# A change to a kernel

A Trainium2 kernel in raw Bass. Each change is traced through the code before it is run; then its result is given, and at the end why.

## The kernel

This version passes the check below. Parts that the changes do not touch are left out, as marked.

~~~python
from contextlib import ExitStack
import concourse.bass as bass
from concourse import mybir
F32 = mybir.dt.float32
BF16 = mybir.dt.bfloat16
F8 = mybir.dt.float8e4
I32 = mybir.dt.int32
ALU = mybir.AluOpType
ACT = mybir.ActivationFunctionType
X = mybir.AxisListType.X
P = 128
D = 32
G = 62
EC = P * G
HB = 98
NP = HB * P
BG = 14
# ... lines 18 to 21 left out
REC = D + 1
WIN = 256
YA = D + 1
# ... lines 25 to 32 left out
WHOLE = (P - 1) // 16 * 16
# ... lines 34 to 36 left out
        self.turn, self.slot = turn, slot
# ... lines 38 to 41 left out
        self.turn, self.place = turn, place
# ... lines 43 to 52 left out
        self.hs = slice(self.h0, self.h0 + self.n)
        self.across = slice(self.h0 * P, (self.h0 + self.n) * P)
    def ahead(self, k):
        past, place = divmod(self.place + k, self.per_turn)
# ... lines 57 to 64 left out
def build_program(nc, x, src, dst, edge_attr, edge_weight, eps, w1, b1, w2, b2, w_lin, w_src, w_tgt,
                  gate_bias, out):
    N = x.shape[0]
    E = src.shape[0]
    L = eps.shape[0]
    NCH = -(-E // EC)
# ... lines 71 to 76 left out
    NT = NP + 2 * P
    QUADS = E // (QUAD * TILE)
    TILES = QUAD * QUADS
    REST = N - (P - 1) * HB
# ... lines 81 to 86 left out
    w_dram = nc.dram_tensor("slot_weight", (NCH, P, HB), F32, kind="Internal").ap()
    x2p_dram = nc.dram_tensor("x2_parts", (NT, 3 * D), BF16, kind="Internal").ap()
# ... lines 89 to 92 left out
    with ExitStack() as ctx:
        def sb(name, shape, dt=F32, scope=ctx):
# ... lines 95 to 97 left out
        banks = ctx.enter_context(nc.psum_tensor("banks", [P, 8, BANK], F32))
        ident = sb("ident", [P, P])
        ident_bf = sb("ident_bf", [P, P], BF16)
        ones = sb("ones", [P, P])
        stack = sb("stack", [P, D])
# ... lines 103 to 106 left out
        eps_col = sb("eps_col", [P, 1])
# ... lines 108 to 110 left out
        xs = sb("xs", [P, HB, D])
        lodl = sb("lodl", [P, NCH, 2 * HB], BF16)
        stat = sb("stat", [P, HB])
# ... lines 114 to 126 left out
        earlier = sb("earlier", [P, G, P], BF16, sort)
# ... lines 128 to 151 left out
        before = sb("before", [P, 2, 31, HB, 2], BF16, sort)
# ... lines 153 to 156 left out
        parts = sb("parts", [P, HB, 3, D], BF16, mid)
        agg = sb("agg", [P, NT], F32, mid)
# ... lines 159 to 170 left out
        agg3 = sb("agg3", [P, NT], F32, late)
        w_all = sb("w_all", [P, NCH, HB], F32, late)
        parts3 = sb("parts3", [P, HB, 3, YA], BF16, late)
# ... lines 174 to 187 left out
        dis = sb("dis", [P, HB], F32, late)
# ... lines 189 to 232 left out
        rooms = (room01, room01, room23, room23)
        grid = banks[:, :, :].rearrange("p c n -> p (c n)")[:, 0:HB * D].rearrange("p (b f) -> p b f", f=D)
# ... lines 235 to 238 left out
        far_p = far(5, WIN, 1)
# ... lines 240 to 245 stand in the diff
            sem("lows_made"), sem("lows_turned"), sem("base_made"), sem("base_spread"))
# ... lines 247 to 265 left out
        added = {q: sem(f"added{q}") for q in (0, 1, 3)}
# ... lines 267 to 276 left out
        weights_in, pass_kept = sem("weights_in"), hot_t_made[3]
        turned = {q: sem(f"turned{q}") for q in (0, 1, 3)}
        params_cleared = {q: sem(f"params_cleared{q}") for q in (1, 2)}
        params_in = {q: sem(f"params_in{q}") for q in (1, 2)}
        tabled = sem("tabled")
        inner_made = {q: sem(f"inner_made{q}") for q in (1, 2)}
        inner_turned = {q: sem(f"inner_turned{q}") for q in (1, 2)}
        inner_copied = {q: sem(f"inner_copied{q}") for q in (1, 2)}
        hidden, rectified = sem("hidden"), sem("rectified")
        projected = {q: sem(f"projected{q}") for q in (1, 2)}
        evacuated = {q: sem(f"evacuated{q}") for q in (1, 2)}
        centred = [sem(f"centred{q}") for q in range(4)]
        rooted = [sem(f"rooted{q}") for q in range(4)]
        ready = [sem(f"ready{q}") for q in range(4)]
        stored = [sem(f"stored{q}") for q in range(4)]
# ... lines 292 to 313 left out
        def chunks(eng, first=0):
# ... lines 315 to 350 left out
        def node_view(table, cols):
            return table[0:NP, cols].rearrange("(l h) f -> l h f", h=HB)
# ... lines 353 to 357 left out
        def _(sp):
# ... lines 359 to 424 left out
            def load_params(layer):
                room = rooms[layer]
                if layer == 1:
                    sp.wait_ge(params_cleared[1], 2)
                    for q in range(4):
                        d = slice(q * D, (q + 1) * D)
                        sp.dma_start(room.w1_row[d, d], w1[last_layer, :, :]).then_inc(params_in[1], 16)
                        sp.dma_start(room.w2_row[d, d], w2[last_layer, :, :]).then_inc(params_in[1], 16)
                        sp.dma_start(room.b1_col[d, :], b1[last_layer, :].rearrange("(n a) -> n a", a=1)
                                     ).then_inc(params_in[1], 16)
                    sp.dma_start(room.b2_all, b2[last_layer:last_layer + 1, :].to_broadcast([P, D])
                                 ).then_inc(params_in[1], 16)
                    sp.dma_start(room.scale, row(eps)[:, last_layer:last_layer + 1].to_broadcast([P, 1])
                                 ).then_inc(params_in[1], 16)
                if layer == 2:
                    sp.wait_ge(params_cleared[2], 1)
                    for q in range(4):
                        d = slice(q * D, (q + 1) * D)
                        sp.dma_start(room.wt[d, 0, d], w_lin).then_inc(params_in[2], 16)
                    sp.dma_start(room.vec_src, row(w_src).to_broadcast([P, D])).then_inc(params_in[2], 16)
# ... lines 445 to 457 stand in the diff
                             .rearrange("c h r -> c (h r)").to_broadcast([P, BG * P])
# ... lines 459 to 462 left out
            def load_far(blk):
                sp.dma_start(dl_bc[:, blk.across],
# ... lines 465 to 476 left out
            def load_chunk(chunk, par):
                base = window_base(sp, chunk + 1)
                with nc.allow_non_contiguous_dma(reason="rows of four"):
                    sp.dma_start(b_win[:, par, :, :], bp_dram[bass.ds(base, WIN), :].rearrange(
                        "(a p) f -> p a f", p=P)).then_inc(chunk_in[1][par], 16)
            def fast():
# ... lines 483 to 494 stand in the diff
                for k in range(BPC):
                    load_dl(nth(k))
                for blk, more in by_pass():
# ... lines 498 to 500 left out
                    if more >= RING:
# ... lines 502 to 508 stand in the diff
                sp.wait_ge(near_out, 16 * BLOCKS)
# ... lines 510 to 537 left out
            def general():
                for layer in range(4):
                    sp.dma_start(z_dram.rearrange("(p a) q -> p a q", p=P),
                                 zeros[:, 0:REC].unsqueeze(1).to_broadcast([P, NT // P, REC])).then_inc(z_zeroed, 16)
                    load_tiles(layer)
                    sp.wait_ge(tiles_done, layer + 1)
                    sp.dma_start(rooms[layer].hs, node_view(z_dram, slice(0, D))).then_inc(z_back, 16)
                    if layer == 2:
                        with nc.allow_non_contiguous_dma(reason="one word per node"):
                            sp.dma_start(deg[:, :].unsqueeze(2), node_view(z_dram, slice(D, D + 1))
# ... lines 548 to 554 stand in the diff
                    if layer == 2:
                        sp.dma_start(node_view(y_dram, slice(0, D)), room23.hs).then_inc(stored[2], 16)
                        with nc.allow_non_contiguous_dma(reason="one word per node"):
                            sp.dma_start(node_view(y_dram, slice(D, D + 1)), room23.a.unsqueeze(2)
                                         ).then_inc(stored[2], 16)
                            sp.dma_start(node_view(y_dram, slice(D + 1, D + 2)), room23.b.unsqueeze(2)
                                         ).then_inc(stored[2], 16)
                        sp.wait_ge(stored[2], 48)
# ... lines 563 to 565 left out
        def _(pool):
            pool.memset(ident[:, :], 0.0).then_inc(made, 1)
# ... lines 568 to 611 left out
            def fast():
# ... lines 613 to 618 left out
            def general():
# ... lines 620 to 623 left out
                for layer in range(4):
                    table = general_tables[layer]
                    cols = table.shape[1]
                    half, past = layer // 2, 16 * QUADS * (layer % 2)
                    if layer:
                        pool.wait_ge(stored[layer - 1], 48 if layer == 3 else 16)
                    pool.wait_ge(z_zeroed, 16 * (layer + 1))
                    with pool.Fori(0, QUADS) as t:
                        wait_alone(pool, ends_in[layer], 32 * t + 32)
                        for j in range(QUAD):
# ... lines 634 to 644 left out
                            pool.indirect_dma_start(
                                out=z_dram, out_offset=bass.IndirectOffsetOnAxis(ap=gen.target, axis=0),
                                in_=gen.totals, in_offset=None, compute_op=ALU.add).then_inc(tile_out[half][j], 16)
                            wait_alone(pool, tile_out[half][j], 16 * t + (past + 16))
# ... lines 649 to 656 stand in the diff
            v.memset(src_n[96:P, NCH - 1, :], 1 << 21)
            dve.drain().then_inc(cleared, 1)
            v.memset(zeros[:, :], 0.0)
            v.memset(xs[:, :, :], 0.0)
            dve.drain().then_inc(cleared, 1)
            v.memset(eps_col[:, :], EPS)
            v.memset(windows[:, :], NP)
# ... lines 664 to 759 left out
            def split(parts_of, rest):
                for q in range(3):
                    v.tensor_copy(parts_of(q), rest)
                    dve.drain()
# ... lines 764 to 793 stand in the diff
                    v.tensor_scalar(dis[:, :], deg[:, :], 1.0, None, ALU.max)
                    dve.drain().then_inc(deg_made, 1)
                    dve.sem_inc(inner_made[2], 1)
                    dve.wait_ge(deg_rooted, 1)
# ... lines 798 to 860 stand in the diff
                ids = lodl[:, bass.ds(blk.chunk, 1), HB + blk.h0:HB + blk.h0 + blk.n].rearrange(
                    "p c (a t) -> p (c a) t", t=2)
                steps = iota_d[:, :, :] if q == 3 else far_d
                v.tensor_tensor(hot[:, blk.slot, 0:half], ids.unsqueeze(2).to_broadcast([P, half, WIN, 2]),
                                steps.unsqueeze(1).to_broadcast([P, half, WIN, 2]), ALU.is_equal
                                ).then_inc(hot_d_made[q], 1)
            def make_hot_t(q, blk):
# ... lines 868 to 872 left out
                v.tensor_tensor(by_two(hot_t[:, blk.slot, 0:blk.n * P]), by_two(lo_bc[:, blk.across]),
                                far_p.to_broadcast([P, blk.n * P // 2, 2]), ALU.is_equal).then_inc(hot_t_made[q], 1)
# ... lines 875 to 987 left out
            def sum_gated():
# ... lines 989 to 1023 left out
                dve.drain().then_inc(added[3], 1)
            def fast():
# ... lines 1026 to 1029 left out
                v.tensor_copy(room01.hs, xs[:, :, :])
                v.memset(agg[:, :], 0.0)
                dve.drain()
# ... lines 1033 to 1045 stand in the diff
                    dve.wait_ge(rows_out[slot], 16 * (TURNS + 1))
                dve.wait_ge(x_in, 32)
# ... lines 1048 to 1050 left out
                for layer in range(4):
                    half, past = layer // 2, 16 * QUADS * (layer % 2)
                    key = 0 if layer == 2 else 1
                    with dve.Fori(0, QUADS) as t:
                        for j in range(QUAD):
# ... lines 1056 to 1085 left out
                            if layer == 3:
# ... lines 1087 to 1090 left out
                                v.tensor_scalar(gen.msg[:, 0:D], gen.got[:, 0:D], gen.logit, None, ALU.mult)
                            dve.drain().then_inc(same_made, 1)
                            dve.wait_ge(tile_sum, number + 1)
                            v.tensor_copy(gen.totals, banks[0:TILE, 1, 0:REC])
# ... lines 1095 to 1101 stand in the diff
            s = nc.scalar
# ... lines 1103 to 1129 left out
            def copy_moved(c):
# ... lines 1131 to 1134 left out
                act.wait_ge(rows_out[c.slot], 16 * c.turn + 16)
                s.copy(rows_now[:, c.slot, :], banks[0:HB, 6, 0:2 * P]).then_inc(rows_copied, 1)
# ... lines 1137 to 1141 left out
            for c, last in chunks(act):
                if not last:
                    copy_prefixes(Chunk(c.turn + c.slot, 1 - c.slot))
# ... lines 1145 to 1153 stand in the diff
                def copy_rows(g):
                    act.wait_ge(inner_turned[layer], g + 1)
# ... lines 1156 to 1179 stand in the diff
                              .rearrange("c h r -> c (h r)").to_broadcast([P, blk.n * P])
# ... lines 1181 to 1259 left out
                    make_gate(blk)
# ... lines 1261 to 1276 stand in the diff
                        with act.Fori(0, TILES) as t:
                            act.wait_ge(gate_in, t + 1)
                            s.activation(gen.logit, gen.logit, ACT.Sigmoid).then_inc(gate_out, 1)
                    nodes(layer)
            fast_or_general(act, fast, general)
        @block.tensor
        def _(pe):
# ... lines 1284 to 1290 left out
            t.transpose(banks[0:NCH, 6, P:2 * P], high[:, :], ident[:, :]).then_inc(lows_turned, 1)
# ... lines 1292 to 1297 left out
            def count_before(c):
                pe.wait_ge(hot_h_made, c.number + 1)
                for g in range(G):
                    mm = t.matmul(banks[:, 0, 0:HB], band[:, P - 1 - g:2 * P - 1 - g], group_of(hot_h[:, c.slot], g),
                                  start=(g == 0), stop=(g == G - 1))
                mm.then_inc(grouped, 1)
                for k in range(FILLS):
# ... lines 1305 to 1307 left out
                    for j in range(4 if k < FILLS - 1 else 2):
                        g = 4 * k + j
                        sums = banks[:, 1 + k % 4, j * HB:(j + 1) * HB]
                        t.matmul(sums, below[:, :], group_of(hot_h[:, c.slot], g), start=True, stop=False)
                        mm = t.matmul(sums, earlier[:, g, :], in_group[:, :], start=False, stop=True)
                    mm.then_inc(prefixed, 1)
            def move(c):
                pe.wait_ge(moved_made, c.number + 1)
                for g in range(G):
                    mm = t.matmul(banks[:, 5, 0:2 * HB].rearrange("p (q h) -> p q h", q=2), group_of(hot_r, g),
                                  moved[:, :, g // 2, :, g % 2], start=(g == 0), stop=(g == G - 1))
                mm.then_inc(moved_done, 1)
                pe.wait_ge(lodl_made, c.number + 1)
                pe.wait_ge(rows_copied, c.number + 1)
                for q in (0, 1):
                    mm = t.matmul(banks[0:HB, 6, q * P:(q + 1) * P],
                                  lodl[:, bass.ds(c.number, 1), q * HB:(q + 1) * HB].rearrange("p c h -> p (c h)"),
                                  ident_bf[:, :], start=True, stop=True)
                mm.then_inc(rows_turned, 1)
            count_before(Chunk(0, 0))
            for c, last in chunks(pe):
                if not last:
                    count_before(Chunk(c.turn + c.slot, 1 - c.slot))
                move(c)
            pe.wait_ge(worst_made, 1)
# ... lines 1333 to 1357 stand in the diff
                    if layer == 1:
                        pe.wait_ge(rectified, g + 1)
                    if g >= 4:
# ... lines 1361 to 1384 stand in the diff
                         ).then_inc(summed[q], 2)
            def slots_of(blk, g):
                return slice(g * P, (g + 1) * P)
            def kept_of(blk, g):
                return slice((blk.h0 + g) * P, (blk.h0 + g + 1) * P)
            def sum_block(q, blk, rows, hot):
                pe.wait_ge(hot_d_made[q], blk.number + 1)
                if blk.b == 0:
                    pe.wait_ge(added[q], blk.chunk + 1)
                for g in range(blk.n):
                    mm = t.matmul(banks[0:3 * D, 6 + blk.par, 0:WIN], rows[:, g, :],
                                  hot[:, blk.slot, g // 2, :, g % 2], start=(blk.b == 0 and g == 0),
                                  stop=(blk.b == blk.per_chunk - 1 and g == blk.n - 1))
                mm.then_inc(summed[q], 1)
            def sum_sources():
                def gather(blk):
                    pe.wait_ge(hot_t_made[0], blk.number + 1)
                    for g in range(blk.n):
                        mm = t.matmul(banks[:, 2 * blk.slot + g // 5, 3 * D * (g % 5):3 * D * (g % 5 + 1)],
# ... lines 1404 to 1414 left out
            def sum_edges():
                def gather(blk):
                    pe.wait_ge(hot_t_made[1], blk.number + 1)
                    for g in range(BG):
                        for q in range(3):
                            mm = t.matmul(banks[:, blk.slot, D * g:D * g + D], hot_t[:, blk.slot, slots_of(blk, g)],
# ... lines 1421 to 1474 left out
            def sum_gated():
                def gather(blk):
# ... lines 1477 to 1479 left out
                    for g in range(BG):
# ... lines 1481 to 1484 left out
                        for k in (0, 1):
                            mm = t.matmul(banks[:, blk.third, at + YA:at + 36], hot_far[:, blk.b, k, slots_of(blk, g)],
                                          b_win[:, blk.par, k, 0:3], start=(k == 0), stop=(k == 1))
                    mm.then_inc(gathered[3], 1)
# ... lines 1489 to 1497 left out
            def fast():
# ... lines 1499 to 1517 stand in the diff
                        number = i + TILES * layer
                        pe.wait_ge(keys_made, number + 1)
                        t.matmul(banks[0:TILE, 0, 0:TILE], gen.wide, ident[0:TILE, 0:TILE], start=True, stop=True
                                 ).then_inc(keys_turned, 1)
                        pe.wait_ge(same_made, number + 1)
# ... lines 1523 to 1529 stand in the diff
def kernel(**inputs):
# ... lines 1531 to 1538 left out
        args.append(nc.dram_tensor(name, a.shape, mybir.dt.from_np(a.dtype), kind="ExternalInput").ap())
# ... lines 1540 to 1544 left out
~~~

## The check

Each version is built for the chip and then run in the instruction-level simulator with its race detector on. The run must end, and the outputs must be finite and agree with the reference within bounds. A version can fail by a data race, a semaphore race, a deadlock, NaN or inf, wrong values, a read of memory that it has not written, or a refusal by the build. The simulator fills memory that was never written with NaN and refuses most reads of bytes that still belong to an earlier tile.

## Change 1, to the kernel above

~~~diff
--- before.py
+++ after.py
@@ -240,6 +240,27 @@
         far_h, far_r = far(7, 0, HB), far(7, HB, P)
         far_lo, far_dl = far(7, HB + P, G // 2), far(7, HB + P + G // 2, G // 2)
         groups = [range(h, min(h + 4, HB)) for h in range(0, HB, 4)]
+        thirds, quarters = ((0, 32), (32, 64), (64, HB)), ((0, 24), (24, 48), (48, 72), (72, HB))
+        pieces = (thirds, quarters, thirds, thirds)
+        def groups_of(layer, k):
+            first, end = pieces[layer][k]
+            return range(first // 4, (end + 3) // 4)
+        def sums_at(layer, k):
+            first, end = pieces[layer][k]
+            if layer != 1:
+                return grid[:, first:end, :]
+            return banks[:, 2 * (k % 2):2 * (k % 2) + 2, :].rearrange("p c n -> p (c n)")[
+                :, 0:(end - first) * D].rearrange("p (b f) -> p b f", f=D)
+        def inner_at(layer, g):
+            if layer == 1:
+                return banks[:, 4, g % 2 * P:g % 2 * P + P]
+            return banks[:, g % 2, 0:P]
+        def hidden_at(g):
+            return banks[:, 5, g % 2 * P:g % 2 * P + P]
+        def projected_at(layer, g):
+            if layer == 1:
+                return banks[:, 6 + g % 2, g % 4 // 2 * P:g % 4 // 2 * P + P]
+            return banks[:, 4 + g % 4, 0:P]
         made, numbered, src_in, dst_in, x_in, cleared = (sem("made"), sem("numbered"), sem("src_in"), sem("dst_in"),
                                                          sem("x_in"), sem("cleared"))
         lows_made, lows_turned, base_made, base_spread = (
@@ -445,13 +466,19 @@
                     sp.dma_start(room.vec_tgt, row(w_tgt).to_broadcast([P, D])).then_inc(params_in[2], 16)
                     sp.dma_start(room.bias, row(gate_bias).to_broadcast([P, 1])).then_inc(params_in[2], 16)
             def store_out():
-                sp.wait_ge(ready[3], 1)
-                for first, end in ((0, WHOLE), (WHOLE, P - 1)):
-                    sp.dma_start(out[first * HB:end * HB, :].rearrange("(l h) f -> l h f", h=HB), xs[first:end, :, :]
-                                 ).then_inc(stored[3], 16)
-                sp.dma_start(out[(P - 1) * HB:N, :].rearrange("(l h) f -> l h f", h=REST), xs[P - 1:P, 0:REST, :]
-                             ).then_inc(stored[3], 16)
-                sp.wait_ge(stored[3], 48)
+                stores = 0
+                for k, (a, b) in enumerate(pieces[3]):
+                    sp.wait_ge(ready[3], k + 1)
+                    for first, end in ((0, WHOLE), (WHOLE, P - 1)):
+                        sp.dma_start(out[first * HB:end * HB, :].rearrange("(l h) f -> l h f", h=HB)[:, a:b, :],
+                                     xs[first:end, a:b, :]).then_inc(stored[3], 16)
+                        stores += 16
+                    if a < REST:
+                        end = min(b, REST)
+                        sp.dma_start(out[(P - 1) * HB + a:(P - 1) * HB + end, :].rearrange("(l h) f -> l h f", h=end - a),
+                                     xs[P - 1:P, a:end, :]).then_inc(stored[3], 16)
+                        stores += 16
+                sp.wait_ge(stored[3], stores)
             def load_dl(blk):
                 sp.dma_start(dl_bc[:, room_of(blk)],
                              row_dram[blk.chunk:blk.chunk + 1, 1, blk.h0:blk.h0 + BG, :]
@@ -483,12 +510,14 @@
                 load_params(1)
                 for slot in (0, 1):
                     sp.wait_ge(w_out[slot], 16 * (TURNS + 1))
-                sp.wait_ge(turned[1], 1)
-                sp.dma_start(w_all[:, :, :], w_dram.rearrange("c p h -> p c h")).then_inc(weights_in, 16)
-                sp.wait_ge(ready[1], 1)
-                sp.dma_start(node_view(x2p_dram, slice(0, 3 * D)), parts[:, :, :, :].rearrange("p h q f -> p h (q f)")
-                             ).then_inc(stored[1], 16)
-                sp.wait_ge(stored[1], 16)
+                for k, (first, end) in enumerate(pieces[1]):
+                    if k == 2:
+                        sp.wait_ge(turned[1], len(pieces[1]))
+                        sp.dma_start(w_all[:, :, :], w_dram.rearrange("c p h -> p c h")).then_inc(weights_in, 16)
+                    sp.wait_ge(ready[1], k + 1)
+                    sp.dma_start(node_view(x2p_dram, slice(0, 3 * D))[:, first:end, :],
+                                 parts[:, first:end, :, :].rearrange("p h q f -> p h (q f)")).then_inc(stored[1], 16)
+                sp.wait_ge(stored[1], 16 * len(pieces[1]))
                 first = Block(0, 0)
                 for k in range(RING):
                     load_window(nth(k))
@@ -502,7 +531,7 @@
                         load_window(nth(blk.number + RING))
                     store_far(blk)
                 load_params(2)
-                sp.wait_ge(ready[2], 1)
+                sp.wait_ge(ready[2], len(pieces[2]))
                 with nc.allow_non_contiguous_dma(reason="rows of four"):
                     sp.dma_start(node_view(bp_dram, slice(0, 4)), room23.b_parts).then_inc(stored[2], 16)
                 sp.wait_ge(stored[2], 16)
@@ -548,7 +577,7 @@
                                          ).then_inc(z_back, 16)
                     load_params(layer)
                     if layer < 3:
-                        sp.wait_ge(ready[layer], 1)
+                        sp.wait_ge(ready[layer], len(pieces[layer]))
                     if layer < 2:
                         sp.dma_start(node_view(t_dram, slice(0, D)), xs[:, :, :]).then_inc(stored[layer], 16)
                         sp.wait_ge(stored[layer], 16)
@@ -649,8 +678,8 @@
                         pool.sem_inc(quads_done, 1)
                     pool.sem_inc(tiles_done, 1)
             fast_or_general(pool, fast, general)
-        across = lambda v: v.unsqueeze(2).to_broadcast([P, HB, D])
-        along = lambda v: v.unsqueeze(1).to_broadcast([P, HB, D])
+        across = lambda v: v.unsqueeze(2).to_broadcast([P, v.shape[1], D])
+        along = lambda v, n: v.unsqueeze(1).to_broadcast([P, n, D])
         @block.vector
         def _(dve):
             v = nc.vector
@@ -764,30 +793,93 @@
                     if q < 2:
                         v.tensor_tensor(rest, rest, parts_of(q), ALU.subtract)
                         dve.drain()
-            def nodes(layer, sums, fast):
-                room = rooms[layer]
+            def nodes(layer, fast):
+                room, cuts = rooms[layer], pieces[layer]
+                def sums_of(k):
+                    if not fast:
+                        return room.hs[:, cuts[k][0]:cuts[k][1], :]
+                    dve.wait_ge(turned[layer], k + 1)
+                    return sums_at(layer, k)
+                def centre(k):
+                    a, b = cuts[k]
+                    rows, temp, means = xs[:, a:b, :], room.tmp[:, a:b, :], stat[:, a:b]
+                    dve.drain()
+                    v.tensor_reduce(means, rows, X, ALU.add)
+                    dve.drain()
+                    v.tensor_scalar(means, means, 1.0 / D, None, ALU.mult)
+                    dve.drain()
+                    v.tensor_tensor(rows, rows, across(means), ALU.subtract)
+                    dve.drain()
+                    v.tensor_tensor(temp, rows, rows, ALU.mult)
+                    dve.drain()
+                    v.tensor_reduce(means, temp, X, ALU.add).then_inc(centred[layer], 1)
+                def scale(k):
+                    a, b = cuts[k]
+                    rows, roots = xs[:, a:b, :], stat[:, a:b]
+                    dve.wait_ge(rooted[layer], k + 1)
+                    v.reciprocal(roots, roots)
+                    dve.drain()
+                    v.tensor_tensor(rows, rows, across(roots), ALU.mult)
+                    dve.drain()
+                    if layer < 2 and fast:
+                        v.tensor_copy(room.hs[:, a:b, :], rows)
+                        dve.drain()
+                        split(lambda q: parts[:, a:b, q, :], room.hs[:, a:b, :])
+                    if layer == 2:
+                        temp = room.tmp[:, a:b, :]
+                        if k == 0:
+                            dve.wait_ge(params_in[2], 16 * 7)
+                        v.tensor_tensor(temp, rows, along(room.vec_src, b - a), ALU.mult)
+                        dve.drain()
+                        v.tensor_reduce(room.a[:, a:b], temp, X, ALU.add)
+                        dve.drain()
+                        v.tensor_tensor(temp, rows, along(room.vec_tgt, b - a), ALU.mult)
+                        v.tensor_tensor(room.hs[:, a:b, :], rows, across(dis[:, a:b]), ALU.mult)
+                        dve.drain()
+                        v.tensor_reduce(room.b[:, a:b], temp, X, ALU.add)
+                        if fast:
+                            split(lambda q: parts3[:, a:b, q, 0:D], room.hs[:, a:b, :])
+                        if k == len(cuts) - 1:
+                            dve.drain()
+                            v.tensor_scalar(room.b, room.b, room.bias, None, ALU.add)
+                            dve.drain()
+                            if fast:
+                                v.tensor_copy(room.b_left, room.b)
+                                v.memset(room.b_parts, 0.0)
+                                dve.drain()
+                                split(lambda q: parts3[:, :, q, D], room.a)
+                                split(lambda q: room.b_parts[:, :, q], room.b_left)
+                    dve.drain().then_inc(ready[layer], 1)
+                def add_inner(k):
+                    a, b = cuts[k]
+                    v.scalar_tensor_tensor(out=room.hs[:, a:b, :], in0=xs[:, a:b, :], scalar=room.scale, in1=sums_of(k),
+                                           op0=ALU.mult, op1=ALU.add)
+                    dve.drain().then_inc(inner_made[1], 1)
                 if layer == 1:
                     v.memset(room.w1_row, 0.0).then_inc(params_cleared[1], 1)
                     v.memset(room.w2_row, 0.0).then_inc(params_cleared[1], 1)
                     dve.wait_ge(tabled, 1)
                     v.tensor_copy(room.wt.rearrange("f a g -> f (a g)"), banks[:, 7, 0:2 * P]).then_inc(tabled, 1)
                     v.tensor_scalar(room.scale, room.scale, 1.0, None, ALU.add)
-                    if fast:
-                        dve.wait_ge(turned[1], 1)
                     dve.drain()
-                    v.scalar_tensor_tensor(out=room.hs, in0=xs[:, :, :], scalar=room.scale, in1=sums,
-                                           op0=ALU.mult, op1=ALU.add)
-                    dve.drain().then_inc(inner_made[1], 1)
-                    for g, blocks in enumerate(groups):
-                        dve.wait_ge(projected[1], g + 1)
-                        n = len(blocks)
-                        v.tensor_tensor(room.hs[:, blocks[0]:blocks[0] + n, :],
-                                        room.b2_all.unsqueeze(1).to_broadcast([P, n, D]),
-                                        banks[:, 4 + g % 4, 0:n * D].rearrange("p (b f) -> p b f", f=D), ALU.add
-                                        ).then_inc(evacuated[1], 1)
-                    dve.drain()
-                    v.scalar_tensor_tensor(out=xs[:, :, :], in0=room.hs, scalar=0.0, in1=xs[:, :, :],
-                                           op0=ALU.max, op1=ALU.add)
+                    add_inner(0)
+                    add_inner(1)
+                    for k, (a, b) in enumerate(cuts):
+                        for g in groups_of(1, k):
+                            dve.wait_ge(projected[1], g + 1)
+                            blocks = groups[g]
+                            n = len(blocks)
+                            v.tensor_tensor(room.hs[:, blocks[0]:blocks[0] + n, :],
+                                            room.b2_all.unsqueeze(1).to_broadcast([P, n, D]),
+                                            projected_at(1, g)[:, 0:n * D].rearrange("p (b f) -> p b f", f=D), ALU.add
+                                            ).then_inc(evacuated[1], 1)
+                        dve.drain()
+                        v.scalar_tensor_tensor(out=xs[:, a:b, :], in0=room.hs[:, a:b, :], scalar=0.0,
+                                               in1=xs[:, a:b, :], op0=ALU.max, op1=ALU.add)
+                        centre(k)
+                        scale(k)
+                        if k + 2 < len(cuts):
+                            add_inner(k + 2)
                 if layer == 2:
                     v.memset(room.wt, 0.0).then_inc(params_cleared[2], 1)
                     v.tensor_scalar(stat[:, :], deg[:, :], 1.0, None, ALU.min)
@@ -798,63 +890,31 @@
                     v.reciprocal(dis[:, :], dis[:, :])
                     dve.drain()
                     v.tensor_tensor(dis[:, :], dis[:, :], stat[:, :], ALU.mult)
-                    for g, blocks in enumerate(groups):
-                        dve.wait_ge(projected[2], g + 1)
-                        rows = xs[:, blocks[0]:blocks[-1] + 1, :]
-                        v.tensor_tensor(rows, rows, banks[:, 4 + g % 4, 0:len(blocks) * D].rearrange(
-                            "p (b f) -> p b f", f=D), ALU.add).then_inc(evacuated[2], 1)
-                if layer == 3:
-                    if fast:
-                        dve.wait_ge(turned[3], 1)
-                    v.tensor_tensor(room.hs, across(dis[:, :]), sums, ALU.mult)
                     dve.drain()
-                    v.tensor_tensor(xs[:, :, :], xs[:, :, :], room.hs, ALU.add)
-                if layer == 0:
-                    if fast:
-                        dve.wait_ge(turned[0], 1)
-                    v.tensor_tensor(xs[:, :, :], xs[:, :, :], sums, ALU.add)
-                dve.drain()
-                v.tensor_reduce(stat[:, :], xs[:, :, :], X, ALU.add)
-                dve.drain()
-                v.tensor_scalar(stat[:, :], stat[:, :], 1.0 / D, None, ALU.mult)
-                dve.drain()
-                v.tensor_tensor(xs[:, :, :], xs[:, :, :], across(stat[:, :]), ALU.subtract)
-                dve.drain()
-                v.tensor_tensor(room.tmp, xs[:, :, :], xs[:, :, :], ALU.mult)
-                dve.drain()
-                v.tensor_reduce(stat[:, :], room.tmp, X, ALU.add).then_inc(centred[layer], 1)
-                dve.wait_ge(rooted[layer], 1)
-                v.reciprocal(stat[:, :], stat[:, :])
-                dve.drain()
-                v.tensor_tensor(xs[:, :, :], xs[:, :, :], across(stat[:, :]), ALU.mult)
-                dve.drain()
-                if layer < 2 and fast:
-                    v.tensor_copy(room.hs, xs[:, :, :])
-                    if layer == 0:
-                        v.memset(agg[:, :], 0.0)
-                    dve.drain()
-                    split(lambda q: parts[:, :, q, :], room.hs)
-                if layer == 2:
-                    dve.wait_ge(params_in[2], 16 * 7)
-                    v.tensor_tensor(room.tmp, xs[:, :, :], along(room.vec_src), ALU.mult)
-                    dve.drain()
-                    v.tensor_reduce(room.a, room.tmp, X, ALU.add)
-                    dve.drain()
-                    v.tensor_tensor(room.tmp, xs[:, :, :], along(room.vec_tgt), ALU.mult)
-                    v.tensor_tensor(room.hs, xs[:, :, :], across(dis[:, :]), ALU.mult)
-                    dve.drain()
-                    v.tensor_reduce(room.b, room.tmp, X, ALU.add)
-                    dve.drain()
-                    v.tensor_scalar(room.b, room.b, room.bias, None, ALU.add)
-                    dve.drain()
-                    if fast:
-                        v.tensor_copy(room.b_left, room.b)
-                        v.memset(room.b_parts, 0.0)
-                        dve.drain()
-                        split(lambda q: parts3[:, :, q, 0:D], room.hs)
-                        split(lambda q: parts3[:, :, q, D], room.a)
-                        split(lambda q: room.b_parts[:, :, q], room.b_left)
-                dve.drain().then_inc(ready[layer], 1)
+                    for k in range(len(cuts)):
+                        for g in groups_of(2, k):
+                            dve.wait_ge(projected[2], g + 1)
+                            rows = xs[:, groups[g][0]:groups[g][-1] + 1, :]
+                            v.tensor_tensor(rows, rows, projected_at(2, g)[:, 0:len(groups[g]) * D].rearrange(
+                                "p (b f) -> p b f", f=D), ALU.add).then_inc(evacuated[2], 1)
+                        centre(k)
+                        if k:
+                            scale(k - 1)
+                    scale(len(cuts) - 1)
+                if layer in (0, 3):
+                    for k, (a, b) in enumerate(cuts):
+                        sums = sums_of(k)
+                        if layer == 3:
+                            v.tensor_tensor(room.hs[:, a:b, :], across(dis[:, a:b]), sums, ALU.mult)
+                            dve.drain()
+                            sums = room.hs[:, a:b, :]
+                        v.tensor_tensor(xs[:, a:b, :], xs[:, a:b, :], sums, ALU.add)
+                        centre(k)
+                        if layer == 0 and fast and k == len(cuts) - 1:
+                            v.memset(agg[:, :], 0.0)
+                        if k:
+                            scale(k - 1)
+                    scale(len(cuts) - 1)
             def make_hot_d(q, blk, hot):
                 dve.wait_ge(summed[q], blk.number + 1)
                 half = blk.n // 2
@@ -1033,13 +1093,13 @@
                 split(lambda q: parts[:, :, q, :], room01.hs)
                 dve.drain().then_inc(parts_made, 1)
                 sum_sources()
-                nodes(0, grid, True)
+                nodes(0, True)
                 sum_edges()
-                nodes(1, grid, True)
+                nodes(1, True)
                 sum_targets()
-                nodes(2, rooms[2].hs, True)
+                nodes(2, True)
                 sum_gated()
-                nodes(3, grid, True)
+                nodes(3, True)
             def general():
                 dve.wait_ge(moved_done, NCH + 1)
                 for slot in (0, 1):
@@ -1095,7 +1155,7 @@
                             dve.drain().then_inc(totals_made, 1)
                     back += 32 if layer == 2 else 16
                     dve.wait_ge(z_back, back)
-                    nodes(layer, rooms[layer].hs, False)
+                    nodes(layer, False)
             fast_or_general(dve, fast, general)
         @block.scalar
         def _(act):
@@ -1145,9 +1205,10 @@
                 copy_moved(c)
             for slot in (0, 1):
                 act.wait_ge(rows_out[slot], 16 * (TURNS + 1))
-            def root(layer):
-                act.wait_ge(centred[layer], 1)
-                s.activation(stat[:, :], stat[:, :], ACT.Sqrt, bias=eps_col[:, :], scale=1.0 / D
+            def root(layer, k):
+                a, b = pieces[layer][k]
+                act.wait_ge(centred[layer], k + 1)
+                s.activation(stat[:, a:b], stat[:, a:b], ACT.Sqrt, bias=eps_col[:, :], scale=1.0 / D
                              ).then_inc(rooted[layer], 1)
             def nodes(layer):
                 room = rooms[layer]
@@ -1156,24 +1217,33 @@
                     if layer == 2 and g >= 2:
                         act.wait_ge(projected[2], g - 1)
                     m = len(groups[g]) * D
-                    s.copy(room.inner[0:m, g % 2, :], banks[0:m, g % 2, 0:P]).then_inc(inner_copied[layer], 1)
+                    s.copy(room.inner[0:m, g % 2, :], inner_at(layer, g)[0:m, :]).then_inc(inner_copied[layer], 1)
                 if layer == 2:
                     act.wait_ge(deg_made, 1)
                     s.activation(dis[:, :], dis[:, :], ACT.Sqrt).then_inc(deg_rooted, 1)
-                    for g in range(len(groups)):
-                        copy_rows(g)
+                    for k in range(len(pieces[2])):
+                        for g in groups_of(2, k):
+                            copy_rows(g)
+                        if k:
+                            root(2, k - 1)
+                    root(2, len(pieces[2]) - 1)
                 if layer == 1:
-                    copy_rows(0)
-                    for g in range(len(groups)):
-                        if g + 1 < len(groups):
-                            copy_rows(g + 1)
-                        act.wait_ge(hidden, g + 1)
-                        if g >= 2:
-                            act.wait_ge(projected[1], g - 1)
-                        m = len(groups[g]) * D
-                        s.activation(room.inner2[0:m, g % 2, :], banks[0:m, 2 + g % 2, 0:P], ACT.Relu,
-                                     bias=room.b1_col[0:m, :]).then_inc(rectified, 1)
-                root(layer)
+                    for k in range(len(pieces[1])):
+                        some = groups_of(1, k)
+                        copy_rows(some[0])
+                        for g in some:
+                            if g + 1 in some:
+                                copy_rows(g + 1)
+                            act.wait_ge(hidden, g + 1)
+                            if g >= 2:
+                                act.wait_ge(projected[1], g - 1)
+                            m = len(groups[g]) * D
+                            s.activation(room.inner2[0:m, g % 2, :], hidden_at(g)[0:m, :], ACT.Relu,
+                                         bias=room.b1_col[0:m, :]).then_inc(rectified, 1)
+                        root(1, k)
+                if layer in (0, 3):
+                    for k in range(len(pieces[layer])):
+                        root(layer, k)
             def load_lo(blk):
                 act.dma_start(lo_bc[:, blk.across],
                               row_dram[bass.ds(blk.chunk, 1), 0, blk.hs, :]
@@ -1261,16 +1331,16 @@
             def fast():
                 act.wait_ge(parts_made, 1)
                 sum_sources()
-                root(0)
-                act.wait_ge(ready[0], 1)
+                nodes(0)
+                act.wait_ge(ready[0], len(pieces[0]))
                 sum_edges()
                 nodes(1)
-                act.wait_ge(ready[1], 1)
+                act.wait_ge(ready[1], len(pieces[1]))
                 sum_targets()
                 nodes(2)
-                act.wait_ge(ready[2], 1)
+                act.wait_ge(ready[2], len(pieces[2]))
                 sum_gated()
-                root(3)
+                nodes(3)
             def general():
                 for layer in range(4):
                     if layer == 3:
@@ -1333,25 +1403,22 @@
             t.matmul(banks[0:1, 7, BANK - 1:BANK], worst[:, 0:1], ones[:, 0:1], start=True, stop=False)
             t.matmul(banks[0:1, 7, BANK - 1:BANK], spread[:, 0:1], ones[0:NCH, 0:1], start=False, stop=True
                      ).then_inc(worst_summed, 1)
-            def turn_sums(q, table):
+            def turn_sums(q, table, k):
+                first, end = pieces[q][k]
+                by_block = table[:, 0:NP].rearrange("k (l h) -> k h l", h=HB)
+                place = sums_at(q, k)
+                for h in range(first, end):
+                    mm = t.matmul(place[:, h - first, :], by_block[:, h, :], stack[:, :], start=True, stop=True)
+                mm.then_inc(turned[q], 1)
+            def turn_all(q, table):
                 pe.wait_ge(added[q], NCH + 3)
-                by_block = table[:, 0:NP].rearrange("k (l h) -> k h l", h=HB)
-                for h in range(HB):
-                    mm = t.matmul(grid[:, h, :], by_block[:, h, :], stack[:, :], start=True, stop=True)
-                mm.then_inc(turned[q], 1)
-            def nodes(layer):
+                for k in range(len(pieces[q])):
+                    turn_sums(q, table, k)
+            def nodes(layer, fast):
                 room = rooms[layer]
-                if layer == 1:
-                    pe.wait_ge(params_in[1], 16 * 14)
-                    t.transpose(banks[:, 7, 0:P], room.w1_row, ident[:, :])
-                    t.transpose(banks[:, 7, P:2 * P], room.w2_row, ident[:, :]).then_inc(tabled, 1)
-                    pe.wait_ge(tabled, 2)
-                else:
-                    pe.wait_ge(params_in[2], 16 * 7)
-                pe.wait_ge(inner_made[layer], 1)
                 def turn(g):
                     blocks = groups[g]
-                    t.transpose(banks[0:len(blocks) * D, g % 2, 0:P],
+                    t.transpose(inner_at(layer, g)[0:len(blocks) * D, :],
                                 room.hs[:, blocks[0]:blocks[-1] + 1, :].rearrange("p b f -> p (b f)"),
                                 ident[:, :]).then_inc(inner_turned[layer], 1)
                 def project(g):
@@ -1361,24 +1428,44 @@
                         pe.wait_ge(evacuated[layer], g - 3)
                     rows = room.inner2 if layer == 1 else room.inner
                     m = len(groups[g]) * D
-                    t.matmul(banks[:, 4 + g % 4, 0:m], rows[0:m, g % 2, :],
+                    t.matmul(projected_at(layer, g)[:, 0:m], rows[0:m, g % 2, :],
                              room.wt[0:m, 1 if layer == 1 else 0, 0:m], start=True, stop=True
                              ).then_inc(projected[layer], 1)
-                turn(0)
-                for g in range(len(groups)):
-                    if g + 1 < len(groups):
-                        turn(g + 1)
-                    pe.wait_ge(inner_copied[layer], g + 1)
-                    if layer == 1:
-                        m = len(groups[g]) * D
-                        t.matmul(banks[0:m, 2 + g % 2, 0:P], room.wt[0:m, 0, 0:m], room.inner[0:m, g % 2, :],
-                                 start=True, stop=True).then_inc(hidden, 1)
-                        if g >= 1:
-                            project(g - 1)
-                    else:
+                if layer == 1:
+                    if fast:
+                        pe.wait_ge(added[1], NCH + 3)
+                        turn_sums(1, agg, 0)
+                    pe.wait_ge(params_in[1], 16 * 14)
+                    t.transpose(banks[:, 7, 0:P], room.w1_row, ident[:, :])
+                    t.transpose(banks[:, 7, P:2 * P], room.w2_row, ident[:, :]).then_inc(tabled, 1)
+                    if fast:
+                        turn_sums(1, agg, 1)
+                    pe.wait_ge(tabled, 2)
+                    for k in range(len(pieces[1])):
+                        some = groups_of(1, k)
+                        pe.wait_ge(inner_made[1], k + 1)
+                        turn(some[0])
+                        for g in some:
+                            if g + 1 in some:
+                                turn(g + 1)
+                            pe.wait_ge(inner_copied[1], g + 1)
+                            m = len(groups[g]) * D
+                            t.matmul(hidden_at(g)[0:m, :], room.wt[0:m, 0, 0:m], room.inner[0:m, g % 2, :],
+                                     start=True, stop=True).then_inc(hidden, 1)
+                            if g > some[0]:
+                                project(g - 1)
+                        project(some[-1])
+                        if fast and k + 2 < len(pieces[1]):
+                            turn_sums(1, agg, k + 2)
+                else:
+                    pe.wait_ge(params_in[2], 16 * 7)
+                    pe.wait_ge(inner_made[2], 1)
+                    turn(0)
+                    for g in range(len(groups)):
+                        if g + 1 < len(groups):
+                            turn(g + 1)
+                        pe.wait_ge(inner_copied[2], g + 1)
                         project(g)
-                if layer == 1:
-                    project(len(groups) - 1)
             null = zeros[:, :].bitcast(BF16)
             def start_sums(q):
                 t.matmul(banks[0:3 * D, 7, 0:WIN], null[0:1, 0:3 * D], null[0:1, 0:WIN], start=True, stop=True
@@ -1499,19 +1586,18 @@
                 pe.wait_ge(parts_made, 1)
                 start_sums(0)
                 sum_sources()
-                turn_sums(0, agg)
-                pe.wait_ge(ready[0], 1)
+                turn_all(0, agg)
+                pe.wait_ge(ready[0], len(pieces[0]))
                 start_sums(1)
                 sum_edges()
-                turn_sums(1, agg)
-                nodes(1)
-                pe.wait_ge(ready[1], 1)
+                nodes(1, True)
+                pe.wait_ge(ready[1], len(pieces[1]))
                 sum_targets()
-                nodes(2)
-                pe.wait_ge(ready[2], 1)
+                nodes(2, True)
+                pe.wait_ge(ready[2], len(pieces[2]))
                 start_sums(3)
                 sum_gated()
-                turn_sums(3, agg3)
+                turn_all(3, agg3)
             def general():
                 for layer in range(4):
                     with pe.Fori(0, TILES) as i:
@@ -1523,7 +1609,7 @@
                         t.matmul(banks[0:TILE, 1, 0:REC], gen.same, gen.msg, start=True, stop=True
                                  ).then_inc(tile_sum, 1)
                     if layer in (1, 2):
-                        nodes(layer)
+                        nodes(layer, False)
             fast_or_general(pe, fast, general)
 _INS = ["x", "src", "dst", "edge_attr_32", "edge_weight", "L1_gnn_eps", "L1_gnn_W1", "L1_gnn_b1",
         "L1_gnn_W2", "L1_gnn_b2", "L2_gnn_weight", "L3_gnn_w_src", "L3_gnn_w_tgt", "L3_gnn_gate_bias"]
~~~

### Trace

1. The hunks, in order.
- Helpers: `pieces` (thirds, quarters for layer 1), `groups_of`, `sums_at` (layer 1: banks 0-1 or 2-3), `inner_at` (layer 1: two halves of bank 4), `hidden_at` (two halves of bank 5), `projected_at` (layer 1: banks 6, 7).
- `store_out`: per-piece stores, `ready[3]`, `stored[3]`.
- SP `fast`: per-piece `x2p_dram` stores, `w_all` load moved to k == 2, `turned[1]`, `ready[1]`, `stored[1]`.
- SP waits on `ready[2]` and `ready[layer]` raised to the piece count.
- `across`, `along` take their length from the operand.
- DVE `nodes`: rewritten per piece; `turned`, `centred`, `rooted`, `ready`, `inner_made[1]`, `evacuated`; the `agg` memset moves.
- DVE callers drop `sums`.
- ACT `root(layer, k)`, `copy_rows`, Relu: new PSUM addresses, per-piece loops, raised `ready` waits.
- PE `turn_sums(q, table, k)`, `turn_all`, `nodes(layer, fast)`.

2. Group ranges. `groups` has 25 entries, and group 24 holds blocks 96-97. Quarters give groups 0-5, 6-11, 12-17 and 18-24, since (98+3)//4 = 25. Thirds give 0-7, 8-15, 16-24. Every group appears once. The largest layer-1 piece is 26·32 = 832 fp32, inside the 1024 of two banks, and each 32-wide matmul output lies within one bank.

3. Layer 0, fast: do DVE reads of `grid` meet PE writes? A third of 32 blocks is 1024 fp32, so the pieces take banks 0-1, 2-3 and 4-6. `turn_all` writes piece k+1 while DVE, past `dve.wait_ge(turned[layer], k + 1)`, reads piece k, in other banks. The `agg` memset sits at k == 2, after `turned[0] >= 3`, which the last matmul reading `agg` raises. Layer 3 has the same bank split.

4. Counts for layers 0, 2, 3. DVE runs centre(0), centre(1), scale(0), centre(2), scale(1), scale(2). ACT `root(layer, k)` waits `centred >= k+1` and touches `stat[:, a:b]` only, disjoint from the slice DVE works on. `ready` ends at 3, matching the raised waits. In layer 2 `stat` is read by `v.tensor_tensor(dis, dis, stat, ...)`, and a `dve.drain()` precedes centre(0). ACT `root(2, 0)` follows the copies of groups 8-15; those need `projected[2] >= g-1`, and project(g) needs `evacuated >= g-3`, which DVE supplies before scale(0). No cycle forms.

5. `store_out`. WHOLE = 127//16·16 = 112. Each piece issues two stores plus one when `a < REST`; N is not printed, but `stores` is counted alongside. Store k reads `xs[:, a:b]`, finished at `ready[3] >= k+1`, while DVE writes later slices. One final wait takes the full count.

6. SP layer 1. `turned[1] >= 4` at k == 2: PE issues `turn_sums(1, agg, 3)` after piece 1, which needs nothing from SP beyond `params_in[1]`. `stored[1]` ends at 64. Whether `w_all` shares bytes with a buffer other than `agg` is decided by lines left out.

7. Layer 1, bank 4. PE order for piece 0:
`pe.wait_ge(inner_made[1], 1)`, turn(0) into `banks[:, 4, 0:128]`, raising `inner_turned[1]` to 1; then at g = 0, `if g + 1 in some: turn(g + 1)` writes `banks[:, 4, 128:256]`; only afterwards comes `pe.wait_ge(inner_copied[1], g + 1)`.
ACT: `copy_rows(0)` waits `inner_turned >= 1` and reads `inner_at(1, 0)[0:128, :]`, bank 4, all four quadrants.
Is turn(1) ordered against copy_rows(0)? `turn` is printed whole and holds no wait. The wait on `inner_copied` follows turn(1) in the PE stream, and copy_rows(0) waits only for 1, not 2. Only copy_rows(0) waits for the completion of turn(0); turn(1) has no wait and follows turn(0) in the PE stream. So a TensorE write and a ScalarE read of bank 4, m = 128 partitions each, have no order between them. Before the change they used `banks[.., g % 2, 0:P]`, banks 0 and 1.

8. Does a different column range save it? The Trainium skill, "PSUM — Partial Sum Buffer", states that two engines on one bank and quadrant collide even at disjoint columns, and that guards go by bank, not address. Columns 0:128 and 128:256 of bank 4 are the same bank and the same quadrants. The conflict stands at g = 0.

9. Middle trip, g = 3. turn(4) writes half 0 of bank 4 after `inner_copied >= 3` (passed at g = 2), so the bytes read by copy 2 are free. Copy 3 reads half 1 and is awaited only after turn(4). The bank conflict recurs on every trip but the last of each piece; the last, g = 24, has no following turn.

10. Layer 1, bank 5. The hidden matmul g writes `hidden_at(g)`, and ACT's Relu g reads it after `hidden >= g+1`. PE at g = 1: waits `inner_copied >= 2`, writes `banks[:, 5, 128:256]`, then project(0) waits `rectified >= 1`. ACT issues copy_rows(1) before Relu 0, so `inner_copied >= 2` does not cover Relu 0, which reads `banks[:, 5, 0:128]`. Hidden 1 and Relu 0 are a second unordered pair, formerly banks 2 and 3.

11. Layer 1, banks 6 and 7. g = 0: bank 6 columns 0:128; g = 1: bank 7 0:128; g = 2: bank 6 128:256; g = 3: bank 7 128:256; g = 4: bank 6 0:128. The wait is `if g >= 4: pe.wait_ge(evacuated[layer], g - 3)`. project(2) has no `evacuated` wait, while DVE reads bank 6 for group 0 after `projected >= 1`. At g = 4 the wait of 1 covers group 0 only, not group 2 in the same bank. This is a third conflict. The table in `banks[:, 7, 0:2 * P]` is safe: `pe.wait_ge(tabled, 2)` precedes project(1).

12. Sums reuse. `turn_sums(1, agg, 2)` rewrites banks 0-1, read by add_inner(0), which completed before `inner_made[1] >= 1`. Piece 3 rewrites banks 2-3 after `inner_made >= 2`. add_inner(2) waits `turned[1] >= 3`. Both reuses are ordered.

13. Deadlock in layer 1? PE piece 1 needs copies from ACT, which first waits in `root(1, 0)` for centre(0). DVE reaches centre(0) after `projected >= 6`, which `project(some[-1])` gives. add_inner(2) precedes the evacuation of piece 1 and needs only `turn_sums` 2, issued after piece 0. The chain advances.

14. Operands. Each DVE instruction takes at most one PSUM input; the changed matmul outputs are fp32 of at most 128 columns; SBUF allocation is unchanged. `split` on slices writes `parts[:, a:b]` before `ready`.

15. Weighing. Counts, bounds and byte-level reuse close. Steps 7, 10 and 11 show unordered TensorE writes against ScalarE or VectorE reads within one PSUM bank, on both the fast and general paths. The earliest is turn(1) against copy_rows(0) in bank 4, with no ordering on any schedule; banks 5 and 6 follow. The pairs touch disjoint bytes, so a pass remains possible only if the detector judges by address. The forecast is a PSUM bank conflict in layer 1.

Verdict before the run: it fails with a data race (chance of passing: 17 in 100).

### Result

The version failed with a data race.

~~~text
PsumBankConflict: PSUM bank conflict (core 0): Activation READ(banks) and the earlier PE WRITE(banks) both use PSUM bank 4, partitions 0-31, and nothing orders them: the earlier instruction is PE instruction #43733 and engine Activation is only synchronized with PE instructions through #43732.
Prior Instruction I-64381 :  PE Matmult out=[dt.float32@banks_set+2176:[[4096, 128], [1, 128]]] in=[dt.float32@ident_set:[[128, 128], [1, 128]], dt.float32@lo_bc_set+128:[[6272, 128], [1, 128]]] start_tensor_calc=True stop_tensor_calc=True is_transpose=True tile_size=(128, 128) tile_position=(0, 0)  update:S[inner_turned1]++1
Current Instruction I-38415 : ACT TensorCopy wait:S[inner_turned1]>=1 out=[dt.float32@hot_d_set+512:[[3584, 128], [1, 128]]] in=[dt.float32@banks_set+2048:[[4096, 128], [1, 128]]]  update:S[inner_copied1]++1
~~~

## Trying a fix

Step 7 found it: offset 2176 is turn(1), PE #43733; offset 2048 is copy_rows(0), synchronized only through #43732, both in bank 4. Steps 10 and 11 name the siblings. All eight banks are allotted, so waits must free banks 4 to 7 before each rewrite.

~~~diff
--- before.py
+++ after.py
@@ -1425,6 +1425,7 @@
                     if layer == 1:
                         pe.wait_ge(rectified, g + 1)
-                    if g >= 4:
-                        pe.wait_ge(evacuated[layer], g - 3)
+                    lag = 2 if layer == 1 else 4
+                    if g >= lag:
+                        pe.wait_ge(evacuated[layer], g - lag + 1)
                     rows = room.inner2 if layer == 1 else room.inner
                     m = len(groups[g]) * D
@@ -1447,7 +1448,9 @@
                         turn(some[0])
                         for g in some:
+                            pe.wait_ge(inner_copied[1], g + 1)
                             if g + 1 in some:
                                 turn(g + 1)
-                            pe.wait_ge(inner_copied[1], g + 1)
+                            if g:
+                                pe.wait_ge(rectified, g)
                             m = len(groups[g]) * D
                             t.matmul(hidden_at(g)[0:m, :], room.wt[0:m, 0, 0:m], room.inner[0:m, g % 2, :],
~~~

Copy g now precedes turn(g+1), Relu g-1 precedes hidden g, and evacuation g-2 precedes project(g), also across pieces. ACT issues Relu g-1 before it needs hidden g, and DVE reaches each evacuation after `projected`, so no wait cycle appears. The remaining risk is a later fault hidden so far: rooms whose left-out layouts may share bytes between `tmp`, `a`, `b` and buffers still in use by another piece. Chance of passing: 77 in 100.

The patched version passed the check.

The pass confirms that the waits let the check finish without a bank fault. No run isolates the second or third wait, and this version was not run on a chip. The patch cures the fault and keeps the pieces. It gives up the overlap of turn(g + 1) with copy g, of hidden g with Relu g - 1, and of project(g) with the evacuations of groups g - 3 and g - 2. The forecast's risk of shared room bytes was a guess at left-out lines.

## Why change 1 failed

The deciding rule is in the Trainium skill, "PSUM — Partial Sum Buffer": two engines must be ordered per bank and quadrant, whatever the columns. The original kernel had the same look-ahead PE order, protected by `banks[0:m, g % 2, 0:P]`, which put neighbouring groups in separate banks. A chip would be harmed where the accesses overlap in time: that page reports `PSUM_COLLISION`, status 1004, and wrong data for colliding readers.

The trace in hindsight. Steps 7 and 8 decided it, the first with the pair and the second with the rule. One clause of step 1 is false: only `across` takes its length from the operand, by `v.shape[1]`, while `along` takes it from its new argument `n`; nothing in the verdict rests on it. The message settles step 15's doubt: the detector judges by bank and quadrant, not by address. Its row of 4096 confirms the 512 columns per bank that steps 2 and 3 assumed with `BANK` unprinted. Step 5 rested on the unprinted N and step 6 on the left-out placement of `w_all`; the patched version leaves both as they were and passes. No run shows the conflicts of steps 10 and 11, though the patched version orders both pairs.

To carry over. When a change packs two alternating PSUM slots into column halves of one bank, check each TensorE write against every access by another engine to the same bank and quadrant, in either half: a wait must order one after the other, in either direction. A look-ahead write that needed no such wait while the slots lay in two banks needs one when they share a bank and a quadrant.
